# A change to a kernel

A Trainium2 kernel in raw Bass. Each change is traced through the code before it is run; then its result is given, and at the end why.

## The inputs

From the reference program:

~~~python
kernel_name = 'mk_vit_tower_d2_tok_img768_r4_ec25e6'
~~~

The reference program's inputs, by name, type and shape:

~~~text
x: float32 [16, 3, 96, 96]
L0_tok_ln1_g: float32 [768]
L0_tok_ln1_b: float32 [768]
L0_tok_W: float32 [768, 192]
L0_tok_b: float32 [192]
L0_tok_ln2_g: float32 [192]
L0_tok_ln2_b: float32 [192]
L0_tok_cls_token: float32 [192]
L0_tok_pos_embed: float32 [1, 37, 192]
L0_attn_log_slope: float32 [12]
L0_attn_Wq: float32 [192, 192]
L0_attn_Wk: float32 [192, 192]
L0_attn_Wv: float32 [192, 192]
L0_attn_Wo: float32 [192, 192]
L0_attn_Wg1: float32 [192, 16]
L0_attn_Wg2: float32 [16, 192]
L0_attn_ln_w: float32 [192]
L0_attn_ln_b: float32 [192]
L0_ffn_norm1_w: float32 [192]
L0_ffn_w_qkv: float32 [192, 1152]
L0_ffn_w_out: float32 [768, 192]
L0_ffn_norm2_w: float32 [192]
L0_ffn_w_router: float32 [192, 16]
L0_ffn_w_gate_up: float32 [16, 192, 768]
L0_ffn_w_down: float32 [16, 384, 192]
L1_attn_w_qkv: float32 [576, 192]
L1_attn_g_qkv: float32 [192]
L1_attn_w_proj: float32 [192, 192]
L1_attn_g_proj: float32 [192]
L1_ffn_gate_weight: float32 [8, 192]
L1_ffn_gate_bias: float32 [8]
L1_ffn_w1: float32 [8, 128, 192]
L1_ffn_w2: float32 [8, 192, 128]
L1_ffn_w3: float32 [8, 128, 192]
L1_ffn_sw1: float32 [128, 192]
L1_ffn_sw2: float32 [192, 128]
L1_ffn_sw3: float32 [128, 192]
~~~

## The kernel

This version passes the check below. Parts that the changes do not touch are left out, as marked.

~~~python
from contextlib import ExitStack
import numpy as np
import concourse.bass as bass
from concourse import mybir
ALU = mybir.AluOpType
ACT = mybir.ActivationFunctionType
AX = mybir.AxisListType
F32 = mybir.dt.float32
BF16 = mybir.dt.bfloat16
U32 = mybir.dt.uint32
IMAGES = 16
PATCHES = 36
SEQ = PATCHES + 1
PER_TILE = 3
ROWS = PER_TILE * SEQ
TILES = -(-IMAGES // PER_TILE)
GROUP = 3
GROUPS = TILES // GROUP
COLS = GROUP * ROWS
TOKENS = IMAGES * SEQ
PITCH = 112
PADDED = TILES * PITCH
E = 192
KH = E // 2
PD = 768
PCH = PD // 128
HEADS = 12
HD1 = E // HEADS
HD2 = 64
KV = 3
REP = HEADS // KV
EXPERTS0, FF0 = 16, 384
# ... lines 33 to 38 stand in the diff
ASSIGNED = 2 * TOKENS
BLOCKS = (ASSIGNED + EXPERTS0 * (BLOCK - 1)) // BLOCK
OVERFLOW = BLOCKS - EXPERTS0
# ... lines 42 to 48 stand in the diff
               ("id_high", 2 * TILES), ("id_low", 2 * TILES), ("spare", BLOCKS))
CONST_AT = {}
_at = 0
for _name, _width in CONST_PARTS:
# ... lines 53 to 66 left out
class Semaphores(dict):
    def __init__(self, nc, ctx):
        super().__init__()
        self.nc, self.ctx = nc, ctx
    def __missing__(self, name):
# ... lines 72 to 78 stand in the diff
        def sb(name, shape, dt=F32):
            return ctx.enter_context(nc.sbuf_tensor(name, shape, dt))
# ... lines 81 to 86 left out
        slope_all = sb("slope_sb", [PITCH, HEADS])
        slope_sb = slope_all[0:ROWS]
        ncol_sb = sb("norm_cols_sb", [128, 2, 2])
        wqk2_sb = sb("wqk2_sb", [128, 4, 3, 128])
# ... lines 91 to 97 stand in the diff
        gb_all = sb("gate_bias_sb", [PITCH, EXPERTS1])
        gb_sb = gb_all[0:ROWS]
        EARLY, LATER = 4, 5
        HELD = EARLY + LATER
        FULL = 2 * FF0
        def const(name, rows=128):
            at, width = CONST_AT[name]
            return c_sb[0:rows, at:at + width]
# ... lines 106 to 115 stand in the diff
        tern_scale = sb("tern_scale", [128, 2])
        area_a = sb("area_a", [128, TILES * PD])
        area_b = sb("area_b", [128, PCH * TILES * ROWS])
        area_c = sb("area_c", [128, 8 * TILES * ROWS])
        area_d = sb("area_d", [128, 12 * COLS])
# ... lines 121 to 147 left out
        x_t = sb("x_t", [128, 2, TILES * ROWS])
# ... lines 149 to 154 left out
        PB = 3
        area_e = sb("area_e", [128, 2 * PB * HEADS * ROWS])
        p_buf = part(area_e, 0, ROWS, "s p n", s=PB, p=HEADS, n=ROWS)
# ... lines 158 to 177 left out
        rsum = sb("rsum", [ROWS, TILES, HEADS])
# ... lines 179 to 181 left out
        lg = sb("lg", [ROWS, TILES, EXPERTS0])
# ... lines 183 to 201 left out
        rt = [sb(f"rt{n}", [ROWS, TILES, EXPERTS0]) for n in range(6)]
# ... lines 203 to 213 left out
        at_position = area_d[0:ROWS, 0:TILES * BLOCK].bitcast(BF16).rearrange("p (k n) -> p k n", k=2 * TILES)
        in_block = part(area_d, TILES * BLOCK, ROWS, "k n", k=2 * TILES, n=BLOCKS)
        block_id = area_d[0:ROWS, TILES * BLOCK + 2 * TILES * BLOCKS:TILES * BLOCK + 4 * TILES * BLOCKS].bitcast(
            BF16).rearrange("p (k a n) -> p k a n", k=2 * TILES, a=2)
# ... lines 218 to 226 stand in the diff
        dq = area_d[:, 0:TILES * ROWS]
        qk3 = qk1
        v3 = part(area_d, 6 * COLS, ROWS, "t h n", t=TILES, h=HEADS, n=HD1 + 1)
        v3_wide = part(area_d, 6 * COLS, ROWS, "n", n=TILES * HEADS * (HD1 + 1) + 32)
# ... lines 231 to 234 left out
        def by_tile(slot, width=E, rows=ROWS):
            return slot[:].rearrange("p b (s x) -> p (b s) x", s=2)[0:rows, 0:GROUP, 0:width]
        def tile_cols(t):
            return slice(t * ROWS, (t + 1) * ROWS)
        def group_tiles(g):
            return range(g * GROUP, (g + 1) * GROUP)
        def gt(g):
            return slice(g * GROUP, (g + 1) * GROUP)
        def gcols(g, n=COLS):
            return slice(g * COLS, g * COLS + n)
        def on_tiles(ap, n=GROUP):
            return ap.unsqueeze(1).to_broadcast([ap.shape[0], n, ap.shape[1]])
        def along(ap, n):
            return ap.unsqueeze(2).to_broadcast([ap.shape[0], ap.shape[1], n])
        slot_of = {}
# ... lines 250 to 262 left out
        def whole_tiles(g):
            at = g * COLS
# ... lines 265 to 268 left out
        block = ctx.enter_context(nc.Block())
        @block.tensor
        def _(pe):
            mm, tr = nc.tensor.matmul, nc.tensor.transpose
            def rows_to_columns(src, g, key, ready, *freed_by):
                slot = take(pe, key, *freed_by)
                for i, t in enumerate(group_tiles(g)):
                    at = slice(i * ROWS, (i + 1) * ROWS)
# ... lines 277 to 295 left out
            def packed_pairs(pairs, columns):
# ... lines 297 to 299 left out
                for outs, w in pairs:
                    for b in range(2):
                        half = slice(64 * b, 64 * b + 64)
                        last = mm(outs[b], w[half, 2, :], columns[half, 1, :], start=False, stop=True,
                                  skip_group_check=True)
# ... lines 305 to 359 left out
            def decay_values(t):
                slot = take(pe, ("decay_out", t), ("o1_gated", t + 1))
                pe.wait_ge(S["energy_decayed"], 2 * t + 2)
                for m in range(3):
                    for j in range(4):
                        at = t * E + (4 * m + j) * HD1
# ... lines 366 to 368 left out
            pe.wait_ge(S["v1_silu"], GROUPS)
            pe.wait_ge(S["v1_edge"], 1)
            pe.wait_ge(S["masks_made"], 1)
            def keep_warm(times, bank=None):
                if bank is None:
                    n = ring["uses"] % RING
                    for s, value in ring["freed"][n]:
                        pe.wait_ge(S[s], value)
                    bank = psum[n][:, 0, :]
                for _ in range(times):
                    mm(bank, ident_bf[:], ident_bf[:].unsqueeze(1).to_broadcast([128, 4, 128]), start=True, stop=True)
# ... lines 380 to 387 left out
            for t in range(TILES):
# ... lines 389 to 391 left out
                if t == GROUP + 2:
                    keep_warm(8, slot_of[("decay_out", t - 2)][:, 1, :])
# ... lines 394 to 400 stand in the diff
                n = 4 * g + u
                slot = take(pe, ("qk2", g, u), ("qk2_raw", n + 1))
                packed_pairs([((slot[:, 0, 0:COLS], slot[:, 1, 0:COLS]), wqk2_sb[:, u])],
                             x_t[:, :, gcols(g)]).then_inc(S["qk2_done"], 1)
# ... lines 405 to 411 left out
            for g in range(GROUPS):
# ... lines 413 to 416 left out
                pe.wait_ge(S["x_t_ready"], 2 + g + 1)
# ... lines 418 to 437 left out
            def turn_probs(base, t):
                for u, heads in enumerate((8, 4)):
                    n = base + t
                    slot = take(pe, ("probs_t", n, u), (f"probs_t_kept{u}", n + 1))
                    if base == 0:
                        pe.wait_ge(S["probs_scaled"], 2 * n + u + 1)
                    else:
                        pe.wait_ge(S["probs"], 2 * n + 2)
                    for i in range(heads):
                        last = tr(slot[0:ROWS, i // 4, (i % 4) * ROWS:(i % 4 + 1) * ROWS],
                                  p_buf[:, (TILES + n) % PB, 8 * u + i, :], ident[0:ROWS, 0:ROWS])
                    last.then_inc(S["probs_turned"], 1)
# ... lines 450 to 459 left out
            def project_out2(g):
                pe.wait_ge(S["o2_t_ready"], 3 * g + 3)
                slot = take(pe, ("attn2", g), ("hh_ready", g + 1))
                for i, t in enumerate(group_tiles(g)):
                    for c in range(6):
                        last = mm(by_tile(slot)[:, i, :], o2_t[:, c, tile_cols(t)], wout2_sb[:, c, :],
                                  start=(c == 0), stop=(c == 5))
                last.then_inc(S["attn2_done"], 1)
# ... lines 468 to 473 stand in the diff
                        keep_warm(5)
                    else:
                        keep_warm(4, slot_of[("probs_t", t - 2, 1)][:, 1, :])
# ... lines 477 to 497 left out
            def feed_up(k):
# ... lines 499 to 501 left out
                packed_pairs([([slot[:, part, 0:cols] for part in range(2)], w13_sb[:, order[n]])],
                             x_t[:, :, gcols(g, cols)]).then_inc(S["ff_up"], 1)
# ... lines 504 to 535 left out
            def run_blocks(when):
# ... lines 537 to 543 left out
                def block_up(n):
# ... lines 545 to 548 left out
                    for gate_or_up in range(2):
                        for m in range(FF0 // 128):
                            at = gate_or_up * FF0 + m * 128
                            mm(slot[:, gate_or_up, m * BLOCK:(m + 1) * BLOCK], w[:, at:at + 128], xb_t[:, n % 2, 0, :],
                               start=(m == 0), stop=False, skip_group_check=True)
                    for m in range(FF0 // 128):
                        at = FULL + m * 128
# ... lines 556 to 585 left out
            def turn_ints(g, n):
                pe.wait_ge(S["quantised"], n + 1)
                slot = take(pe, ("ints_t", n), ("ints_t_ready", n + 1))
                view = slot[:].bitcast(BF16)
                for c in range(2):
                    for i, t in enumerate(group_tiles(g)):
                        last = tr(view[0:KH, c, i * 112:i * 112 + ROWS], q_int[:, t, c * KH:(c + 1) * KH],
                                  ident_bf[0:ROWS, 0:ROWS])
                last.then_inc(S["ints_turned"], 1)
            def project_ints(g):
                turn_ints(g, g)
                slot = take(pe, ("dq", g), ("dq_ready", g + 1))
                for i, t in enumerate(group_tiles(g)):
                    pe.wait_ge(S["diag_ready"], t + 1)
                    last = mm(slot[:, 0, i * ROWS:(i + 1) * ROWS], ones[0:ROWS, :], diag[:, t % 2, :],
# ... lines 601 to 630 stand in the diff
                pe.wait_ge(S["probs_t_kept0"], n + 1)
                pe.wait_ge(S["probs_t_kept1"], n + 1)
                slot = take(pe, ("attend3", t), ("o3_columns", t + 1))
                for m in range(3):
                    for j in range(4):
                        p = 3 * j + m
                        at = (t * HEADS + 4 * m + j) * (HD1 + 1)
                        last = mm(slot[32 * j:32 * j + 32, 0, m * ROWS:(m + 1) * ROWS], v3_wide[:, at:at + 32],
                                  pt_buf[:, n % PB, p, :], start=True, stop=True)
                last.then_inc(S["attended"], 1)
# ... lines 641 to 646 left out
            def project_out3(g):
                pe.wait_ge(S["ints_t_ready"], 2 + g + 1)
                project_ints_rows(tern[:, :, 960:1152], g, ("attn3", g), "attn3_done", ("h3_ready", g + 1))
            def turn_ff_rows(g):
                pe.wait_ge(S["x_normed"], 6 + g + 1)
                rows_to_columns(xn, g, ("x4_t", g), "x_turned", ("x_t_ready", 4 + g + 1))
            def router_logits1(g):
# ... lines 654 to 707 stand in the diff
                if k in beside:
                    beside[k]()
                feed_down(k - 1)
        @block.sync
        def _(sp):
            def load(dst, src, sem):
                sp.dma_start(dst, src).then_inc(S[sem], 16)
# ... lines 715 to 731 left out
            load(ncol_sb[:], norm_cols, "norm_cols_loaded")
            load(wqk2_sb[:], wqk2, "w_attn2_loaded")
            load(wv2_sb[:], wv2, "w_attn2_loaded")
# ... lines 735 to 740 stand in the diff
            tail = (TILES - 1) * PITCH + TOKENS - (TILES - 1) * ROWS
# ... lines 742 to 748 left out
            def load_expert(b):
                sem = f"expert_loaded{b % HELD}"
                load(expert_up(b), w_gate_up[expert_of(b)], sem)
                load(expert_down(b), w_down[expert_of(b)], sem)
            sp.wait_ge(S["attn1_done"], GROUPS)
# ... lines 754 to 778 left out
            for g in range(GROUPS):
                for k in range(2):
                    at = k * PADDED + g * GROUP * PITCH
# ... lines 782 to 789 left out
            sp.wait_ge(S["stored"], 16 * (2 * GROUPS + 2))
        @block.gpsimd
        def _(pool):
# ... lines 793 to 811 left out
            nc.gpsimd.tensor_tensor(add_rows[:], add_rows[:], pos_sb[:], ALU.add).then_inc(S["embed_rows"], 1)
# ... lines 813 to 819 stand in the diff
                power(LN_EMBED, g)
                power(LN_H0, g)
            for g in range(GROUPS):
                pool.wait_ge(S["h0_ready"], g + 1)
                nc.gpsimd.tensor_tensor(h[1][:, gt(g), :], h[0][:, gt(g), :], on_tiles(re_sb[:, 4, :]),
                                        ALU.add).then_inc(S["h0_shifted"], 1)
# ... lines 826 to 828 left out
            for g in range(GROUPS):
                for u in range(4):
# ... lines 831 to 836 left out
                    for b in range(2):
                        last = nc.gpsimd.tensor_tensor(
                            rcos[:, n % 2, b, :].rearrange("p (i s) -> p i s", s=SEQ),
# ... lines 840 to 845 stand in the diff
                blocks = STAGES[when]
# ... lines 847 to 864 left out
            pool.wait_ge(S["rows_out"], 32 * GROUPS)
# ... lines 866 to 868 left out
            route_blocks("first")
            with pool.If(late):
                first_gathers("late")
                route_blocks("late")
            for g in range(GROUPS):
                power(RMS_TERN, g)
            for g in range(GROUPS):
                for norm in (RMS_PROJ, LN_H3):
                    power(norm, g)
        @block.scalar
        def _(act):
            fn = nc.scalar.activation
            act.wait_ge(S["ln1_loaded"], 16)
            for g in range(GROUPS):
                for u in range(PCH // 2):
                    act.wait_ge(S["patch_turned"], 3 * g + u + 1)
                    for b in ((1,) if g == 0 else (0, 1)):
                        c = 2 * u + b
                        fn(patch_t[:, c, gcols(g)], slot_of[("patch_t", g, u)][:, b, 0:COLS], ACT.Identity,
                           scale=ln1_sb[:, 0, c:c + 1], bias=ln1_sb[:, 1, c:c + 1]).then_inc(S["patch_t_act"], 1)
# ... lines 889 to 893 left out
            def columns(key, turned, n, g, dst, ready):
                act.wait_ge(S[turned], n)
                fn(dst[:, :, gcols(g)], slot_of[key][:, :, 0:COLS], ACT.Copy).then_inc(S[ready], 1)
            for g in range(GROUPS):
                columns(("x0_t", g), "x_turned", g + 1, g, x_t, "x_t_ready")
                for m in range(3):
                    act.wait_ge(S["qk1_done"], 3 * g + m + 1)
                    fn(qk1[:, :, m, gcols(g)], slot_of[("qk1", g, m)][:, :, 0:COLS], ACT.Silu).then_inc(S["qk1_silu"], 1)
                act.wait_ge(S["v1_done"], g + 1)
                fn(v1[:, gt(g), :], by_tile(slot_of[("v1", g)]), ACT.Silu).then_inc(S["v1_silu"], 1)
                act.wait_ge(S["g1_done"], g + 1)
                fn(g1_t[:, gcols(g)], slot_of[("g1", g)][0:KH, 0, 0:COLS], ACT.Copy).then_inc(S["g1_copied"], 1)
                for u, parts in enumerate((slice(0, 2), slice(2, 3))):
                    act.wait_ge(S["gate1_done"], 2 * g + u + 1)
                    fn(gate1[:, parts, gcols(g)], slot_of[("gate1", g, u)][:, 0:2 - u, 0:COLS], ACT.Tanh,
                       scale=0.5).then_inc(S["gate1_tanh"], 1)
            act.wait_ge(S["norm_cols_loaded"], 16)
            for g in range(GROUPS):
                act.wait_ge(S["x_turned"], 2 + g + 1)
                for c in range(2):
                    last = fn(x_t[:, c, gcols(g)], slot_of[("x1_t", g)][:, c, 0:COLS], ACT.Copy,
                              scale=ncol_sb[:, c, 0:1])
                last.then_inc(S["x_t_ready"], 1)
                for u in range(4):
# ... lines 918 to 922 left out
                    fn(raw[:, n % 2], slot_of[("qk2", g, u)][:, :, 0:COLS], ACT.Copy).then_inc(S["qk2_raw"], 1)
                act.wait_ge(S["v2_done"], g + 1)
                src = by_tile(slot_of[("v2", g)])
# ... lines 926 to 928 left out
            def exps(n, unit, heads, src):
                act.wait_ge(S["nmax_ready"], 2 * n + unit + 1)
                if n >= PB:
                    act.wait_ge(S["probs_turned"], 2 * (n - PB + 1))
                for i in range(heads):
                    at = 8 * unit + i
# ... lines 935 to 937 left out
            def turned_probs(n):
                act.wait_ge(S["probs_turned"], 2 * n + 2)
                if n >= PB:
                    act.wait_ge(S["attended"], n - PB + 1)
                fn(pt_buf[:, n % PB, 8:12, :], slot_of[("probs_t", n, 1)][0:ROWS, 0, 0:4 * ROWS].rearrange(
                    "p (i x) -> p i x", x=ROWS), ACT.Copy).then_inc(S["probs_t_kept1"], 1)
            def columns2(t):
                act.wait_ge(S["attended"], t + 1)
                for b, c in enumerate((slice(0, 4), slice(4, 6))):
                    heads = 4 - 2 * b
# ... lines 948 to 961 left out
            for g in range(GROUPS):
                act.wait_ge(S["x_turned"], 4 + g + 1)
                for c in range(2):
# ... lines 965 to 970 stand in the diff
                blocks = STAGES[when]
# ... lines 972 to 993 left out
            def silu(k):
# ... lines 995 to 998 left out
                fn(silu_buf[:, k % 2, 0:cols], slot_of[("ff", k)][:, 0, 0:cols], ACT.Silu).then_inc(S["ff_silu"], 1)
# ... lines 1000 to 1006 left out
            def scales_and_queries(g):
                int_columns(g, g)
                act.wait_ge(S["dq_done"], 3 * g + 3)
                fn(dq[:, gcols(g)], slot_of[("dq", g)][:, 0, 0:COLS], ACT.Copy).then_inc(S["dq_ready"], 1)
                for m in range(3):
                    act.wait_ge(S["qk3_done"], 3 * g + m + 1)
                    fn(qk3[:, 0, m, gcols(g)], slot_of[("qk3", g, m)][:, 0, 0:COLS], ACT.Copy).then_inc(S["q3_copied"], 1)
            def columns3(t):
                act.wait_ge(S["attended"], TILES + t + 1)
# ... lines 1016 to 1023 stand in the diff
                    act.wait_ge(S["below_max"], 2 * t + jp + 1)
                    p = p_buf[:, (TILES + n) % PB, 6 * jp:6 * jp + 6, :]
                    fn(p, p, ACT.Exp, scale=q_scale[:, t:t + 1]).then_inc(S["probs"], 1)
            def all_turned_probs(t):
                n = TILES + t
                act.wait_ge(S["probs_turned"], 2 * n + 1)
                act.wait_ge(S["attended"], n - PB + 1)
                fn(pt_buf[:, n % PB, 0:8, :].rearrange("p (b i) x -> p b (i x)", b=2),
                   slot_of[("probs_t", n, 0)][0:ROWS, :, 0:4 * ROWS], ACT.Copy).then_inc(S["probs_t_kept0"], 1)
                turned_probs(n)
            def sigmoids1(g):
# ... lines 1035 to 1053 stand in the diff
            columns3(4)
            all_turned_probs(5)
            columns3(5)
# ... lines 1057 to 1063 stand in the diff
                    beside[k]()
            act.wait_ge(S["ff_added"], GROUPS * UNITS)
# ... lines 1066 to 1069 left out
        def _(dve):
            v = nc.vector
            link = {"n": 0}
            def after(ins):
                link["n"] += 1
                ins.then_inc(S["dve_step"], 1)
                dve.wait_ge(S["dve_step"], link["n"])
            def statistics(norm, g, src, square=False, pieces=1, rms=None, plain=True, begun=0):
# ... lines 1078 to 1087 left out
                if square:
                    after(v.tensor_tensor(vt[:, norm, gt(g)], mv[:, norm, gt(g), 0], mv[:, norm, gt(g), 0], ALU.mult))
                    v.scalar_tensor_tensor(ve[:, norm, gt(g)], vt[:, norm, gt(g)], EPS[norm], mv[:, norm, gt(g), 1],
                                           ALU.add, ALU.add).then_inc(S["norm_var"], 1)
                if rms is not None:
                    v.tensor_scalar(ve[:, rms, gt(g)], mv[:, norm, gt(g), 1], 1.0 + EPS[rms], EPS[norm] * EPS[rms],
                                    ALU.mult, ALU.add).then_inc(S["norm_var"], 1)
                if not square and plain:
                    v.tensor_scalar(ve[:, norm, gt(g)], mv[:, norm, gt(g), 1], EPS[norm], None,
                                    ALU.add).then_inc(S["norm_var"], 1)
            def normalise(norm, g, dst, src, centre=True, rms=None):
                scale = norm if rms is None else rms
                dve.wait_ge(S["norm_rstd"], nth(scale, g))
# ... lines 1101 to 1186 left out
            def rotated(g, u):
# ... lines 1188 to 1197 left out
                v.tensor_tensor(qk2[:, 2 * u:2 * u + 2, gcols(g)], rsin[:, n % 2], rcos[:, n % 2],
                                ALU.add).then_inc(S["qk2_rotated"], 1)
# ... lines 1200 to 1209 left out
            def negative_max(n, unit, src, per):
                dve.wait_ge(S["score_done"], 2 * n + unit + 1)
                at = (8 if n < TILES else 6) * unit
                dst = nmax[:, n % TILES, at:at + 2 * per].rearrange("p (b i) -> p b i", b=2)
                return v.tensor_reduce(dst, src, AX.X, ALU.max, negate=True)
            def turned_probs(n):
                dve.wait_ge(S["probs_turned"], 2 * n + 1)
                if n >= PB:
# ... lines 1218 to 1238 stand in the diff
            for g in range(GROUPS):
                dve.wait_ge(S["attn2_done"], g + 1)
                v.tensor_tensor(hh[:, gt(g), :], by_tile(slot_of[("attn2", g)]), x2[:, gt(g), :],
                                ALU.add).then_inc(S["hh_ready"], 1)
# ... lines 1243 to 1246 left out
            for g in range(GROUPS):
                dve.wait_ge(S["logits0_done"], g + 1)
                v.tensor_copy(lg[:, gt(g), :], by_tile(slot_of[("logits0", g)], EXPERTS0)).then_inc(S["logits0_copied"], 1)
# ... lines 1250 to 1264 left out
            v.tensor_tensor(hot_bf[:, 0:TILES, :], hot[:, 0], hot[:, 1], ALU.add).then_inc(S["hot_ready"], 1)
# ... lines 1266 to 1437 left out
            def quantised_rows(g):
                dve.wait_ge(S["norm_rstd"], nth(RMS_TERN, g))
                quantise(g, g, rstd[:, RMS_TERN, gt(g)])
                v.tensor_scalar(q_scale[:, gt(g)], amax[:, gt(g), 3], HD1 ** -0.5, None, ALU.mult)
                for t in group_tiles(g):
                    if t >= 2:
# ... lines 1444 to 1461 stand in the diff
                    dve.wait_ge(S["probs_turned"], 2 * (n - PB + 1))
                for jp in range(2):
                    src = slot_of[("score3", t, jp)][0:ROWS, :, 0:COLS].rearrange("p b (i x) -> p b i x", x=ROWS)
                    after(negative_max(n, jp, src, 3))
                    heads = slice(6 * jp, 6 * jp + 6)
                    v.tensor_tensor(p_buf[:, (TILES + n) % PB, heads, :].rearrange("p (b i) x -> p b i x", b=2), src,
                                    nmax[:, t, heads].rearrange("p (b i) -> p b i", b=2).unsqueeze(3).to_broadcast(
                                        [ROWS, 2, 3, ROWS]), ALU.add).then_inc(S["below_max"], 1)
            def scaled3(t):
                dve.wait_ge(S["o3_turned"], t + 1)
                src = slot_of[("o3_rows", t)][0:ROWS, 0, 0:384].rearrange("p (i d) -> p i d", d=32)
                after(v.reciprocal(rsum[:, t, :], src[:, :, HD1]))
                v.tensor_tensor(o3[:, t, :].rearrange("p (i d) -> p i d", d=HD1), src[:, :, 0:HD1],
                                along(rsum[:, t, :], HD1), ALU.mult).then_inc(S["o3_scaled"], 1)
            h2_rows(0)
            quantised_rows(0)
# ... lines 1478 to 1487 stand in the diff
            def h3_rows(g):
                dve.wait_ge(S["attn3_done"], g + 1)
                src = by_tile(slot_of[("attn3", g)])
                for i, t in enumerate(group_tiles(g)):
                    last = v.scalar_tensor_tensor(h[3][:, t, :], src[:, i, :], amax[:, t, 3:4], h[2][:, t, :],
                                                  ALU.mult, ALU.add)
                last.then_inc(S["h3_ready"], 1)
                dve.wait_ge(S["h3_ready"], g + 1)
                statistics(LN_H3, g, h[3][:, gt(g), :])
# ... lines 1497 to 1500 left out
            def ff_rows(g):
                normalise(LN_H3, g, xn[:, gt(g), :], h[3][:, gt(g), :]).then_inc(S["x_normed"], 1)
            def two_largest(g, values, width, hot):
# ... lines 1504 to 1509 left out
                after(v.tensor_copy(top_f[:, gt(g)], top_i[:, gt(g), 0:2]))
                numbers = on_tiles(const("iota", ROWS)[:, 0:width])
# ... lines 1512 to 1524 stand in the diff
                in_group = chosen.rearrange("p t (g e) -> p t g e", e=2)
                v.tensor_copy(in_group[:, :, :, 0], hot8[:, :, 0:4])
                after(v.tensor_copy(in_group[:, :, :, 1], hot8[:, :, 0:4]))
# ... lines 1528 to 1535 stand in the diff
                after(v.tensor_tensor(comb1[:, gt(g)], chosen, along(rden[:, gt(g), 1], 8), ALU.mult))
# ... lines 1537 to 1563 stand in the diff
        at, width = CONST_AT[name]
        c[:value.shape[0], at:at + width] = value.reshape(value.shape[0], width)
    put("ident", np.eye(128))
    n = np.arange(128)
    put("swap", np.eye(128)[n ^ 1])
    r = np.arange(ROWS)
# ... lines 1570 to 1576 stand in the diff
    put("before", np.triu(np.ones((128, 128)), 1))
    e = np.arange(EXPERTS0)
    put("is_one", np.ones((128, EXPERTS0)))
# ... lines 1580 to 1592 left out
    angle = np.arange(SEQ, dtype=np.float32)[None, :] * inverse[(n % HD2) // 2][:, None]
    sign = np.where(n % 2 == 0, -1.0, 1.0)[:, None]
    share = np.array([HD2 ** -0.5, 1.0])[None, :, None]
# ... lines 1596 to 1601 stand in the diff
    from concourse.bass_utils import run_bass_kernel_spmd as _run
    a = {k: np.asarray(x) for k, x in inputs.items()}
    x = a["x"].reshape(IMAGES, 3, 6, 16, 6, 16).transpose(0, 2, 4, 1, 3, 5).reshape(IMAGES, PATCHES, PD)
# ... lines 1605 to 1624 left out
    wqk2 = np.stack([np.concatenate([qkv2[:, p], qkv2[:, q]], axis=1) for p, q in pair_heads], axis=1)
# ... lines 1626 to 1628 left out
    arrays = {
# ... lines 1630 to 1647 left out
        "wrouter0": folded(a["L0_ffn_w_router"]),
        "w_gate_up": np.concatenate([gate_up[:, 0:128], np.concatenate([gate_up[:, 128:E, 0:FF0], gate_up[:, 128:E, FF0:]],
                                                                       axis=1)], axis=2),
# ... lines 1651 to 1656 stand in the diff
        "w13": paired(np.concatenate([a["L1_ffn_w1"], a["L1_ffn_sw1"][None]]).transpose(2, 0, 1),
# ... lines 1658 to 1669 left out
~~~

## The check

Each version is built for the chip and then run in the instruction-level simulator with its race detector on. The run must end, and the outputs must be finite and agree with the reference within bounds. A version can fail by a data race, a semaphore race, a deadlock, NaN or inf, wrong values, a read of memory that it has not written, or a refusal by the build. The simulator fills memory that was never written with NaN and refuses most reads of bytes that still belong to an earlier tile.

## Change 1, to the kernel above

~~~diff
--- before.py
+++ after.py
@@ -33,6 +33,7 @@
 EXPERTS1, FF1 = 8, 128
 UNITS = EXPERTS1 + 1
 MASKED = -1e30
+APART = -2.0 ** 80
 MAGIC = 1.5 * 2.0 ** 23
 RING = 4
 BLOCK = 128
@@ -42,7 +43,7 @@
 MORE = -(-TOKENS // BLOCK) - 1
 SLOTS = BLOCKS * BLOCK
 STAGES = {"first": range(EXPERTS0 + 3), "late": range(EXPERTS0 + 3, BLOCKS)}
-CONST_PARTS = (("ident", 128), ("swap", 128), ("causal", ROWS), ("block", ROWS), ("ahead", ROWS),
+CONST_PARTS = (("ident", 128), ("swap", 128), ("causal", ROWS), ("ahead", ROWS),
                ("keep", ROWS), ("is_patch", 1), ("iota", EXPERTS0), ("cos", 2 * SEQ), ("sin", 2 * SEQ),
                ("before", 128), ("is_one", EXPERTS0), ("own_slot", EXPERTS0), ("over_slot", EXPERTS0), ("steps", MORE),
                ("block_no", OVERFLOW), ("position", BLOCK), ("block_at", BLOCKS),
@@ -72,7 +73,7 @@
         self[name] = self.ctx.enter_context(self.nc.semaphore(name))
         return self[name]
 def vit_tower(nc, consts, patches, w_patch, ln1_gb, rows_e, pos_rows, cls_rows, slopes, wqk1, wv1, wo1, wg1, wg2,
-              norm_cols, wqk2, wv2, wout2, wrouter0, w_gate_up, w_down, w_tern, g_tern, w_gate1, gate_bias,
+              norm_cols, wqk2, wv2, wout2, wrouter0, w_gate_up, w_down, w_tern, tern_masks, g_tern, w_gate1, gate_bias,
               w13, w2, out):
     with ExitStack() as ctx:
         S = Semaphores(nc, ctx)
@@ -91,7 +92,8 @@
         wv2_sb = sb("wv2_sb", [128, 2, E])
         wout2_sb = sb("wout2_sb", [128, 6, E])
         wr0_sb = sb("wr0_sb", [128, 2, EXPERTS0])
-        wt_sb = sb("w_tern_sb", [KH, 2, 5 * E + E])
+        wt_all = sb("w_tern_sb", [KH + PER_TILE, 2, 5 * E + E])
+        wt_sb = wt_all[0:KH]
         gt_all = sb("g_tern_sb", [PITCH, 2, E])
         gt_sb = gt_all[0:ROWS]
         wr1_sb = sb("wr1_sb", [128, 2, EXPERTS1])
@@ -106,10 +108,10 @@
         ident = const("ident")
         ident_bf = sb("ident_bf", [128, 128], BF16)
         causal_bf = sb("causal_bf", [ROWS, ROWS], BF16)
-        block_bf = sb("block_bf", [ROWS, ROWS], BF16)
         ones = sb("ones", [128, 128])
         half_neg = sb("half_neg", [ROWS, TILES])
-        tern = sb("tern", [KH, 2, 6 * E], BF16)
+        tern_all = sb("tern", [KH + PER_TILE, 2, 6 * E], BF16)
+        tern = tern_all[0:KH]
         tern_f = wt_sb
         tern_abs = sb("tern_abs", [KH, 2])
         tern_mean = sb("tern_mean", [128, 2])
@@ -218,9 +220,11 @@
         silu_buf = part(area_w, 0, 128, "s n", s=2, n=COLS)
         hid = part(area_w, 2 * COLS, 128, "s n", s=2, n=COLS)
         q_scale = sb("q_scale", [ROWS, TILES])
+        Q_AT = (EXPERTS1 + 1) * E + 2 * COLS
         amax = sb("amax", [ROWS, TILES, 4])
         q_int = xn[:, TILES // 2:, :].bitcast(BF16).rearrange("p a (b n) -> p (a b) n", n=E)
-        q_int_t = area_d[0:KH, 4 * COLS:6 * COLS].bitcast(BF16).rearrange("p (c n) -> p c n", c=2)
+        q_int_all = area_b[0:KH + PER_TILE, Q_AT:Q_AT + 2 * COLS].bitcast(BF16).rearrange("p (c n) -> p c n", c=2)
+        q_int_t = q_int_all[0:KH]
         qa = y0
         qb = z0
         diag = part(area_d, 6 * COLS + TILES * HEADS * (HD1 + 1) + 32, ROWS, "s n", s=2, n=ROWS)
@@ -394,7 +398,7 @@
                 energies(t)
                 if t:
                     decay_values(t - 1)
-            keep_warm(10, slot_of[("decay_out", TILES - 2)][:, 1, :])
+            keep_warm(20, slot_of[("decay_out", TILES - 2)][:, 1, :])
             decay_values(TILES - 1)
             pe.wait_ge(S["w_attn2_loaded"], 64)
             def project_qk2(g, u):
@@ -468,6 +472,8 @@
             for t in range(TILES):
                 pe.wait_ge(S["qk2_rotated"], 4 * (t // GROUP) + 4)
                 pe.wait_ge(S["v2_copied"], t // GROUP + 1)
+                if t == 2:
+                    keep_warm(10, slot_of[("probs_t", 0, 1)][:, 1, :])
                 masked_scores2(t)
                 if t >= 1:
                     if t == 1:
@@ -601,30 +607,27 @@
                               start=True, stop=True)
                     last.then_inc(S["dq_done"], 1)
                 pe.wait_ge(S["tern_ready"], 1)
+                pe.wait_ge(S["images_marked"], 1)
                 pe.wait_ge(S["ints_t_ready"], g + 1)
                 if g:
                     keep_warm(8, slot_of[("dq", g)][:, 1, :])
                 for m in range(3):
                     slot = take(pe, ("qk3", g, m), ("k3_scaled", 3 * g + m + 1), ("q3_copied", 3 * g + m + 1))
                     for b in range(2):
-                        for c in range(2):
-                            at = b * 384 + m * 128
-                            last = mm(slot[:, b, 0:COLS], tern[:, c, at:at + 128], q_int_t[:, c, gcols(g)],
-                                      start=(c == 0), stop=(c == 1))
+                        at = b * 384 + m * 128
+                        mm(slot[:, b, 0:COLS], tern_all[:, 0, at:at + 128], q_int_all[:, 0, gcols(g)], start=True, stop=False)
+                        last = mm(slot[:, b, 0:COLS], tern[:, 1, at:at + 128], q_int_t[:, 1, gcols(g)], start=False, stop=True)
                     last.then_inc(S["qk3_done"], 1)
                 project_ints_rows(tern[:, :, 768:960], g, ("v3", g), "v3_done", ("v3_scaled", g + 1))
-            def masked_scores3(t):
+            def scores3(t):
                 n = TILES + t
                 for jp in range(2):
                     slot = take(pe, ("score3", t, jp), ("below_max", 2 * t + jp + 1))
-                    for b in range(2):
-                        mm(slot[0:ROWS, b, 0:COLS], ident_bf[0:ROWS, 0:ROWS], on_tiles(block_bf[:], 3),
-                           start=True, stop=False, skip_group_check=True)
                     for m in range(3):
                         for b in range(2):
                             r = 32 * (2 * jp + b)
                             last = mm(slot[0:ROWS, b, m * ROWS:(m + 1) * ROWS], qk3[r:r + 32, 0, m, tile_cols(t)],
-                                      qk3[r:r + 32, 1, m, tile_cols(t)], start=False, stop=True, skip_group_check=True)
+                                      qk3[r:r + 32, 1, m, tile_cols(t)], start=(m == 0), stop=True, skip_group_check=True)
                     last.then_inc(S["score_done"], 1)
             def attend3(t):
                 n = TILES + t
@@ -654,54 +657,52 @@
                 pe.wait_ge(S["w_ff1_loaded"], 64)
                 pe.wait_ge(S["x_t_ready"], 4 + g + 1)
                 project_rows(x_t, wr1_sb, g, ("logits1", g), "logits1_done", ("logits1_sigmoid", g + 1))
-            keep_warm(75)
+            def scored(g):
+                pe.wait_ge(S["k3_scaled"], 3 * g + 3)
+                pe.wait_ge(S["q3_copied"], 3 * g + 3)
+                pe.wait_ge(S["v3_scaled"], g + 1)
+            keep_warm(78)
             project_ints(0)
             pe.wait_ge(S["q3_copied"], 1)
-            keep_warm(14, slot_of[("qk3", 0, 0)][:, 0, :])
-            pe.wait_ge(S["k3_scaled"], 3)
-            pe.wait_ge(S["q3_copied"], 3)
-            pe.wait_ge(S["v3_scaled"], 1)
-            masked_scores3(0)
+            keep_warm(17, slot_of[("qk3", 0, 0)][:, 0, :])
+            scored(0)
+            scores3(0)
+            keep_warm(4)
             project_ints(1)
-            masked_scores3(1)
+            scores3(1)
             turn_probs(TILES, 0)
-            masked_scores3(2)
+            scores3(2)
             turn_probs(TILES, 1)
+            scored(1)
+            scores3(3)
+            turn_probs(TILES, 2)
+            scores3(4)
             attend3(0)
-            pe.wait_ge(S["k3_scaled"], 6)
-            pe.wait_ge(S["q3_copied"], 6)
-            pe.wait_ge(S["v3_scaled"], 2)
-            masked_scores3(3)
-            turn_probs(TILES, 2)
             attend3(1)
+            attend3(2)
             turn_back3(0)
-            attend3(2)
             turn_back3(1)
-            keep_warm(3)
             turn_back3(2)
-            masked_scores3(4)
             turn_probs(TILES, 3)
-            keep_warm(4)
+            keep_warm(4, slot_of[("probs_t", TILES + 3, 1)][:, 1, :])
             attend3(3)
             turn_probs(TILES, 4)
+            scores3(5)
+            keep_warm(3)
+            turn_ints(0, 2)
+            keep_warm(3, slot_of[("probs_t", TILES + 4, 1)][:, 1, :])
+            project_out3(0)
+            attend3(4)
+            turn_probs(TILES, 5)
             turn_back3(3)
-            keep_warm(6)
-            turn_ints(0, 2)
-            masked_scores3(5)
-            attend3(4)
-            project_out3(0)
             turn_back3(4)
-            turn_probs(TILES, 5)
-            keep_warm(4)
             attend3(5)
+            turn_ff_rows(0)
             turn_back3(5)
-            keep_warm(6)
-            turn_ff_rows(0)
-            keep_warm(4)
             router_logits1(0)
             feed_up(0)
-            beside = {1: lambda: turn_ints(1, 3), 2: lambda: project_out3(1), 4: lambda: turn_ff_rows(1),
-                      5: lambda: router_logits1(1)}
+            beside = {1: lambda: turn_ints(1, 3), 3: lambda: project_out3(1), 5: lambda: turn_ff_rows(1),
+                      10: lambda: router_logits1(1)}
             for k in range(1, GROUPS * UNITS + 1):
                 if k < GROUPS * UNITS:
                     feed_up(k)
@@ -735,6 +736,7 @@
             load(wout2_sb[:], wout2.rearrange("(c p) n -> p c n", p=128), "w_attn2_loaded")
             load(wr0_sb[:], wrouter0, "w_attn2_loaded")
             load(wt_sb[:], w_tern.rearrange("(c p) n -> p c n", p=KH), "w_tern_loaded")
+            load(wt_all[KH:, :, 0:768], tern_masks, "tern_masks_loaded")
             load(gt_all[:], g_tern, "g_tern_loaded")
             load(wr1_sb[:], w_gate1, "w_ff1_loaded")
             load(gb_all[:], gate_bias, "w_ff1_loaded")
@@ -813,7 +815,6 @@
             pool.wait_ge(S["embed_rows"], 2)
             nc.gpsimd.tensor_tensor(add_rows[:], add_rows[:], cls_sb[:], ALU.add).then_inc(S["embed_rows"], 1)
             nc.gpsimd.tensor_copy(causal_bf[:], const("causal", ROWS))
-            nc.gpsimd.tensor_copy(block_bf[:], const("block", ROWS))
             nc.gpsimd.tensor_copy(before_bf[:], const("before"))
             nc.gpsimd.tensor_copy(ident_bf[:], ident).then_inc(S["masks_made"], 1)
             for g in range(GROUPS):
@@ -840,6 +841,15 @@
                             raw[:, n % 2, b, :].rearrange("p (i s) -> p i s", s=SEQ),
                             cos[:, u // 3, :].unsqueeze(1).to_broadcast([128, COLS // SEQ, SEQ]), ALU.mult)
                     last.then_inc(S["qk2_cos"], 1)
+            def scaled_probs(t, u):
+                pool.wait_ge(S["sums_inverted"], 2 * t + u + 1)
+                heads = slice(8 * u, 8 + 4 * u)
+                p = p_buf[:, t % PB, heads, :]
+                nc.gpsimd.tensor_tensor(p, p, along(rsum[:, t:t + 1, heads].rearrange("p t h -> p (t h)"), ROWS),
+                                        ALU.mult).then_inc(S["probs_scaled"], 1)
+            for t in range(TILES):
+                for u in range(2):
+                    scaled_probs(t, u)
             for g in range(GROUPS):
                 power(RMS_MOE, g)
             def gather(when, n):
@@ -965,6 +975,11 @@
                     last = fn(m_t[:, c, gcols(g)], slot_of[("m_t", g)][:, c, 0:COLS], ACT.Copy,
                               scale=ncol_sb[:, c, 1:2])
                 last.then_inc(S["m_t_ready"], 1)
+            act.wait_ge(S["tern_masks_loaded"], 16)
+            fn(tern_all[KH:, 0, 0:768], wt_all[KH:, 0, 0:768], ACT.Copy)
+            images = wt_all[KH:, 1, 0:ROWS]
+            fn(q_int_all[KH:, 0, :].rearrange("p (t n) -> p t n", t=TILES), on_tiles(images, TILES),
+               ACT.Copy).then_inc(S["images_marked"], 1)
             act.wait_ge(S["top0_ready"], 1)
             fn(pair_w[:, 1, :], rt[0][:, :, 1], ACT.Exp).then_inc(S["router_exp"], 1)
             def run_blocks(when):
@@ -1016,8 +1031,13 @@
                 if t >= 2:
                     act.wait_ge(S["o3_turned"], t - 1)
                 fn(o3_c[:, t % 2, :], slot_of[("attend3", t)][:, 0, 0:COLS], ACT.Copy).then_inc(S["o3_columns"], 1)
-            for g in range(GROUPS):
-                scales_and_queries(g)
+            def values3(g):
+                act.wait_ge(S["v3_done"], g + 1)
+                src = by_tile(slot_of[("v3", g)])
+                for i, t in enumerate(group_tiles(g)):
+                    last = fn(v3[:, t, :, 0:HD1], src[:, i, :].rearrange("p (k d) -> p k d", k=HEADS), ACT.Copy,
+                              scale=amax[:, t, 3:4])
+                last.then_inc(S["v3_scaled"], 1)
             def exps3(t):
                 n = TILES + t
                 for jp in range(2):
@@ -1035,19 +1055,23 @@
                 act.wait_ge(S["logits1_done"], g + 1)
                 fn(lg[:, gt(g), 0:EXPERTS1], by_tile(slot_of[("logits1", g)], EXPERTS1),
                    ACT.Sigmoid).then_inc(S["logits1_sigmoid"], 1)
+            scales_and_queries(0)
+            values3(0)
+            scales_and_queries(1)
             exps3(0)
+            values3(1)
             exps3(1)
             all_turned_probs(0)
             exps3(2)
             all_turned_probs(1)
+            all_turned_probs(2)
+            exps3(3)
             columns3(0)
-            exps3(3)
-            all_turned_probs(2)
             columns3(1)
+            exps3(4)
             columns3(2)
             all_turned_probs(3)
             columns3(3)
-            exps3(4)
             all_turned_probs(4)
             int_columns(2, 0)
             exps3(5)
@@ -1057,7 +1081,7 @@
             columns(("x4_t", 0), "x_turned", 7, 0, x_t, "x_t_ready")
             sigmoids1(0)
             beside = {1: lambda: int_columns(3, 1),
-                      4: lambda: columns(("x4_t", 1), "x_turned", 8, 1, x_t, "x_t_ready"), 5: lambda: sigmoids1(1)}
+                      5: lambda: columns(("x4_t", 1), "x_turned", 8, 1, x_t, "x_t_ready"), 10: lambda: sigmoids1(1)}
             for k in range(GROUPS * UNITS):
                 silu(k)
                 if k in beside:
@@ -1218,21 +1242,18 @@
                     dve.wait_ge(S["attended"], n - PB + 1)
                 v.tensor_copy(pt_buf[:, n % PB, 0:8, :].rearrange("p (b i) x -> p b (i x)", b=2),
                               slot_of[("probs_t", n, 0)][0:ROWS, :, 0:4 * ROWS]).then_inc(S["probs_t_kept0"], 1)
-            def scaled_probs(t, u):
+            def inverted_sums(t, u):
                 dve.wait_ge(S["probs"], 2 * t + u + 1)
                 heads = slice(8 * u, 8 + 4 * u)
-                after(v.reciprocal(rsum[:, t, heads], rsum[:, t, heads]))
-                p = p_buf[:, t % PB, heads, :]
-                v.tensor_tensor(p, p, along(rsum[:, t:t + 1, heads].rearrange("p t h -> p (t h)"), ROWS),
-                                ALU.mult).then_inc(S["probs_scaled"], 1)
+                v.reciprocal(rsum[:, t, heads], rsum[:, t, heads]).then_inc(S["sums_inverted"], 1)
             for t in range(TILES):
                 for u, per in enumerate((4, 2)):
                     src = slot_of[("score2", t, u)][0:ROWS, :, 0:per * ROWS].rearrange("p b (i x) -> p b i x", x=ROWS)
                     negative_max(t, u, src, per).then_inc(S["nmax_ready"], 1)
-                scaled_probs(t, 0)
                 if t >= 1:
                     turned_probs(t - 1)
-                scaled_probs(t, 1)
+                inverted_sums(t, 0)
+                inverted_sums(t, 1)
             turned_probs(TILES - 1)
             def moe_rows(g):
                 normalise(RMS_MOE, g, xr[:, gt(g), 0:E], hh[:, gt(g), :], centre=False).then_inc(S["x_normed"], 1)
@@ -1444,18 +1465,12 @@
                         dve.wait_ge(S["dq_done"], t - 1)
                     v.tensor_scalar(diag[:, t % 2, :], ident[0:ROWS, 0:ROWS], amax[:, t, 3:4], None,
                                     ALU.mult).then_inc(S["diag_ready"], 1)
-            def keys_and_values3(g):
+            def keys3(g):
                 dve.wait_ge(S["dq_ready"], g + 1)
                 for m in range(3):
                     dve.wait_ge(S["qk3_done"], 3 * g + m + 1)
                     v.tensor_tensor(qk3[:, 1, m, gcols(g)], slot_of[("qk3", g, m)][:, 1, 0:COLS], dq[:, gcols(g)],
                                     ALU.mult).then_inc(S["k3_scaled"], 1)
-                dve.wait_ge(S["v3_done"], g + 1)
-                src = by_tile(slot_of[("v3", g)])
-                for i, t in enumerate(group_tiles(g)):
-                    last = v.tensor_scalar(v3[:, t, :, 0:HD1], src[:, i, :].rearrange("p (k d) -> p k d", k=HEADS),
-                                           amax[:, t, 3:4], None, ALU.mult)
-                last.then_inc(S["v3_scaled"], 1)
             def below_max3(t):
                 n = TILES + t
                 if n >= PB:
@@ -1478,10 +1493,10 @@
             v.memset(v3[:, :, :, HD1:HD1 + 1], 1.0)
             v.memset(v3_wide[:, TILES * HEADS * (HD1 + 1):], 0.0)
             h2_rows(1)
-            keys_and_values3(0)
+            keys3(0)
             quantised_rows(1)
             below_max3(0)
-            keys_and_values3(1)
+            keys3(1)
             def quantised_projection(g):
                 dve.wait_ge(S["norm_rstd"], nth(RMS_PROJ, g))
                 quantise(g, 2 + g, rstd[:, RMS_PROJ, gt(g)])
@@ -1512,13 +1527,12 @@
                 v.tensor_tensor(hot, numbers, along(top_f[:, gt(g), 0], width), ALU.is_equal)
                 after(v.tensor_tensor(rt[3][:, gt(g), 0:width], numbers, along(top_f[:, gt(g), 1], width), ALU.is_equal))
                 after(v.tensor_tensor(hot, hot, rt[3][:, gt(g), 0:width], ALU.add))
-            def combine_weights(g):
+            def begin_weights(g):
                 dve.wait_ge(S["w_ff1_loaded"], 64)
                 dve.wait_ge(S["logits1_sigmoid"], g + 1)
-                score = lg[:, gt(g), 0:EXPERTS1]
                 biased, ranked, hot8, chosen, below = (rt[n][:, gt(g), 0:8] for n in (0, 1, 2, 4, 5))
                 v.memset(ranked, MASKED)
-                after(v.tensor_tensor(biased, score, on_tiles(gb_sb[:]), ALU.add))
+                after(v.tensor_tensor(biased, lg[:, gt(g), 0:EXPERTS1], on_tiles(gb_sb[:]), ALU.add))
                 pairs = biased.rearrange("p t (g e) -> p t g e", e=2)
                 after(v.tensor_tensor(ranked[:, :, 0:4], pairs[:, :, :, 0], pairs[:, :, :, 1], ALU.add))
                 two_largest(g, rt[1], 4, hot8[:, :, 0:4])
@@ -1528,8 +1542,10 @@
                 v.tensor_tensor(ranked, biased, chosen, ALU.mult)
                 after(v.tensor_scalar(below, chosen, -MASKED, MASKED, ALU.mult, ALU.add))
                 after(v.tensor_tensor(ranked, ranked, below, ALU.add))
+            def end_weights(g):
+                hot8, chosen = (rt[n][:, gt(g), 0:8] for n in (2, 4))
                 two_largest(g, rt[1], 8, hot8)
-                after(v.tensor_tensor(chosen, hot8, score, ALU.mult))
+                after(v.tensor_tensor(chosen, hot8, lg[:, gt(g), 0:EXPERTS1], ALU.mult))
                 after(v.tensor_reduce(rden[:, gt(g), 0:1], chosen, AX.X, ALU.add))
                 after(v.tensor_scalar(rden[:, gt(g), 0:1], rden[:, gt(g), 0:1], 1e-6, None, ALU.add))
                 after(v.reciprocal(rden[:, gt(g), 1:2], rden[:, gt(g), 0:1]))
@@ -1537,27 +1553,27 @@
             below_max3(1)
             below_max3(2)
             below_max3(3)
+            below_max3(4)
             for t in range(3):
                 scaled3(t)
             projection_statistics(0)
-            below_max3(4)
             quantised_projection(0)
-            scaled3(3)
             below_max3(5)
             h3_rows(0)
-            scaled3(4)
             ff_rows(0)
-            scaled3(5)
+            for t in range(3, TILES):
+                scaled3(t)
             projection_statistics(1)
-            beside = {0: lambda: quantised_projection(1), 1: lambda: combine_weights(0), 2: lambda: h3_rows(1),
-                      3: lambda: ff_rows(1), 5: lambda: combine_weights(1)}
+            quantised_projection(1)
+            beside = {0: lambda: begin_weights(0), 1: lambda: end_weights(0), 3: lambda: h3_rows(1), 4: lambda: ff_rows(1),
+                      10: lambda: begin_weights(1), 11: lambda: end_weights(1)}
             for k in range(GROUPS * UNITS + 1):
                 if k < GROUPS * UNITS:
                     hidden(k)
+                if k in beside:
+                    beside[k]()
                 if k:
                     add_expert(k - 1)
-                if k in beside:
-                    beside[k]()
 def constants():
     c = np.zeros((128, CONST_WIDTH), np.float32)
     def put(name, value):
@@ -1570,7 +1586,6 @@
     same = r[:, None] // SEQ == r[None, :] // SEQ
     back = r[:, None] - r[None, :]
     put("causal", np.where(same & (back >= 0), 0.0, MASKED))
-    put("block", np.where(same, 0.0, MASKED))
     put("ahead", np.where(same & (back <= 0), -back, 0))
     put("keep", 0.5 * (same & (back <= 0)))
     put("is_patch", (r % SEQ > 0).astype(np.float32)[:, None])
@@ -1596,6 +1611,15 @@
     put("cos", np.cos(angle)[:, None, :] * share)
     put("sin", (sign * np.sin(angle))[:, None, :] * share)
     return c
+def image_masks():
+    m = np.zeros((PER_TILE, 2, 768), np.float32)
+    heads = m[:, 0].reshape(PER_TILE, 2, HEADS, 32)
+    for n in range(PER_TILE):
+        heads[:, 0, :, HD1 + n] = APART
+        heads[n, 0, :, HD1 + n] = 0.0
+        heads[n, 1, :, HD1 + n] = 1.0
+        m[n, 1, n * SEQ:(n + 1) * SEQ] = 1.0
+    return m
 _OUT = (IMAGES, SEQ, E)
 def kernel(**inputs):
     import concourse.bacc as _bacc
@@ -1651,6 +1675,7 @@
         "w_down": a["L0_ffn_w_down"].reshape(EXPERTS0, 3, 128, E).transpose(0, 2, 1, 3),
         "w_tern": np.concatenate([padded_heads(qkv3[:, :E]).reshape(E, 384), padded_heads(qkv3[:, E:2 * E]).reshape(E, 384),
                                   qkv3[:, 2 * E:], a["L1_attn_w_proj"].T], axis=1),
+        "tern_masks": image_masks(),
         "g_tern": on_rows(np.stack([a["L1_attn_g_qkv"], a["L1_attn_g_proj"]])),
         "w_gate1": folded(a["L1_ffn_gate_weight"].T),
         "gate_bias": on_rows(a["L1_ffn_gate_bias"]),
~~~

### Trace

1. Hunks in order.
- Constants: `APART` added, `block` dropped.
- `wt_all` and `tern_all` become 99 partitions (KH = 96 plus 3); `block_bf` goes.
- `q_int_all` moves from `area_d` to `area_b[0:99, Q_AT:Q_AT+666]`.
- PE: more `keep_warm`; qk3 contracts 99 rows for c = 0; `scores3` loses the mask matmul; the phase 3 order changes.
- SP: loads `tern_masks`.
- Pool: takes `scaled_probs`; DVE keeps `inverted_sums`.
- ACT: marks images, takes `values3`, new order.
- DVE: `keys3`; weights split into begin and end; `beside` now runs before `add_expert`.
- Host: `image_masks`.

2. Do the mask values reproduce the old mask? `heads[:, 0, :, HD1+n] = APART`, then `heads[n, 0, :, HD1+n] = 0`, and `heads[n, 1, :, HD1+n] = 1`. Row 96+n of `q_int_all` is 1 on columns n*37 to n*37+36 of each tile. Query element 16+i is therefore 0 when the token is in image i and -2^80 otherwise. Key element 16+i is 1 in image i, then times `dq`. A same-image score gains exactly 0; another gains -2^80*dq. With dq near 1e-2 that is about -1e22, and the exponential gives 0. Even small scales on padding tokens leave it hugely negative and finite in fp32, and -2^80 is exact in bf16. Heads are 32 wide with 16 used, so 16 to 18 are free pad columns. The values hold.

3. Who writes partitions 96 to 98 before PE reads them? SP loads `wt_all[KH:, :, 0:768]`, shape [3, 2, 768], matching `tern_masks`. ACT waits `tern_masks_loaded` at 16, copies c = 0 to `tern_all`, then c = 1 columns 0:111 to `q_int_all[KH:, 0, :]`, 6*111 = 666 bf16, the full c = 0 half. `images_marked` follows on ACT's strict FIFO, and PE waits for it. Start partition 96 is a quadrant start. DVE writes only `tern` rows 0 to 95. The argument and array orders both put `tern_masks` after `w_tern`.

4. Does `q_int_all` fit? Q_AT = 9*192 + 666 = 2394, the end is 3060, and `area_b` has 6*666 = 3996. Who else holds columns 2394 to 3060 between the ACT mark and the last qk3? The mark follows `m_t_ready`, hence `attn2_done`, so attention 2 readers are finished. The other `area_b` views, expert weights included if any, are in omitted lines. The offset formula steps past 9*E plus 2*COLS, but nothing more is decidable.

5. Does the new start flag destroy partial sums? qk3: the first matmul per bank has `start=True` with K = 99, the second `start=False` with K = 96; each b has its own bank. `scores3`: for b, m = 0 starts and clears the bank; m = 1 writes columns 111 to 221 with clear bits and overwrites, as the Trainium skill's PSUM page states; m = 2 likewise. All write the same 111 partitions, no column is accumulated twice, and row tile b keeps its own bank. It closes.

6. Probabilities on Pool. DVE's reciprocal increments `sums_inverted` to 2t+u+1; Pool waits for that value, multiplies `p_buf` and `rsum` (all SBUF), and increments `probs_scaled`, which PE waits for at 2n+u+1. Could it lock? At t = 1 DVE does the maxima, then `turned_probs(0)`, whose PE transposes need Pool's t = 0 work. The t = 0 inverses were issued one trip earlier. The last trip behaves the same. `power(RMS_MOE)` waits behind all twelve on Pool, but attention 2 precedes MoE anyway.

7. `values3` on ACT. Is the ones column still ordered for PE? The DVE memsets of `v3` precede `keys3(0)`, and `scored(0)` waits `k3_scaled` 3. `amax` is written before `diag_ready`, on which `dq_done` and `v3_done` depend. Its rewrite in `quantised_projection(0)` follows `scaled3(2)`, which depends on `attended`, which depends on `v3_scaled`. `attend3(2)` at head 11 reads 32 columns from 35*17 = 595 to 626, past tile 2's end at 612, into tile 3. `scored(1)` waits `v3_scaled` 2 before any attend. It closes.

8. Ring of 4, numbering takes from `project_ints(0)`: ints0 0, dq 1, qk3 2-4, v3 5, s0 6-7, ints1 8, dq 9, qk3 10-12, v3 13, s1 14-15, p0 16-17, s2 18-19, p1 20-21, s3 22-23, p2 24-25, s4 26-27, attends 28-30, backs 31-33, p3 34-35, a3 36, p4 37-38, s5 39-40, ints2 41, attn3 42, a4 43, p5 44-45, backs 46-47, a5 48, x4 49, back 50, logits 51. Take 9 needs `v3_scaled` 1: ACT does `values3(0)` before group 1. DVE's `quantised_rows(1)` at t = 5 waits `dq_done` 4, reached with take 9, before take 10 needs `below_max`. Take 17 needs take 13: `values3(1)` follows `exps3(0)`, fine. Take 30 needs s4's `below_max`: `probs_turned` 16 exists from p1. Take 35 needs `scaled3(0)`, after `below_max3(4)`. Take 40 needs `columns3(3)`, with `o3_turned` 2 met. Take 42 needs `int_columns(2, 0)`, after `all_turned_probs(4)`. Take 46 needs `h3_rows(0)`, after `below_max3(5)`. Take 50 needs `scaled3(3)`, after `ff_rows(0)`. No cycle.

9. `keep_warm` banks. `probs_t` unit 1 uses only bank 0, so bank 1 is idle. The call after ints2 targets the slot of take 38, and the slot returns only at 42. qk3 (0, 0) bank 0 is used after `q3_copied` 1; the slot of take 2 returns at 6. At t = 2, `probs_t` (0, 1) exists from t = 1. No engine reads those banks then.

10. Feed-forward. Group 0: `end_weights(0)` at k = 1 precedes `add_expert(0)`. PE's `project_out3(1)` at k = 3 comes before `feed_down(2)`, and DVE's `h3_rows(1)` is at k = 3 before `add_expert(2)`, so it does not wait on that result. `ff_rows(1)` at k = 4 feeds x4 at k = 5, before unit 9 needs it. Does group 1's first add need weights? `add_expert(9)` runs at k = 10 between `begin_weights(1)` and `end_weights(1)`. The order list is omitted; the old code called `combine_weights(0)` at k = 1 only after `add_expert(0)`, so the first unit used no weights, presumably the shared one. `add_expert(10)` follows `end_weights(1)` at k = 11. It closes on that.

11. The forecast is a pass. The riskiest new access is ACT's early write of `q_int_all[KH:]` into `area_b`; `m_t_ready`'s chain closes the attention 2 side, and omitted views leave the remaining doubt. Of the other new reads, PE's reads of the marked partitions, of the ones column and into tile 3 are closed by `images_marked`, `k3_scaled` and `scored(1)`.

Verdict before the run: it passes the check (chance of passing: 70 in 100).

### Result

The version passed the check. It also gave the right result on a Trainium2 chip.

## Why change 1 passed

A near version failed with a data race:

~~~text
RaceCondition: Serialization hazard (Pool instruction with Q7 core 6 reading SBUF partitions 96-111 then Pool instruction with Q7 core 0 reading SBUF partitions 96-111): the earlier instruction completes at semaphore $226 >= 96 and engine Pool has only waited for $226 >= 80 when the current instruction issues; two Q7 cores both reading, or both writing, the same 16 SBUF partitions at the same time can corrupt data and hang the Pool engine (seen on trn2 hardware). Make the Pool engine wait for the earlier instruction's completion before it issues the current one.
Earlier instruction:
[cut]
~~~

From that version to this one:

~~~diff
--- before.py
+++ after.py
@@ -221,7 +221,8 @@
         hid = part(area_w, 2 * COLS, 128, "s n", s=2, n=COLS)
         q_scale = sb("q_scale", [ROWS, TILES])
+        Q_AT = (EXPERTS1 + 1) * E + 2 * COLS
         amax = sb("amax", [ROWS, TILES, 4])
         q_int = xn[:, TILES // 2:, :].bitcast(BF16).rearrange("p a (b n) -> p (a b) n", n=E)
-        q_int_all = area_d[0:KH + PER_TILE, 4 * COLS:6 * COLS].bitcast(BF16).rearrange("p (c n) -> p c n", c=2)
+        q_int_all = area_b[0:KH + PER_TILE, Q_AT:Q_AT + 2 * COLS].bitcast(BF16).rearrange("p (c n) -> p c n", c=2)
         q_int_t = q_int_all[0:KH]
         qa = y0
@@ -688,5 +689,5 @@
             turn_probs(TILES, 4)
             scores3(5)
-            keep_warm(3, slot_of[("attend3", 3)][:, 1, :])
+            keep_warm(3)
             turn_ints(0, 2)
             keep_warm(3, slot_of[("probs_t", TILES + 4, 1)][:, 1, :])
@@ -880,9 +881,4 @@
                 first_gathers("late")
                 route_blocks("late")
-            pool.wait_ge(S["tern_masks_loaded"], 16)
-            nc.gpsimd.tensor_copy(tern_all[KH:, 0, 0:768], wt_all[KH:, 0, 0:768])
-            images = wt_all[KH:, 1, 0:ROWS]
-            nc.gpsimd.tensor_copy(q_int_all[KH:, 0, :].rearrange("p (t n) -> p t n", t=TILES),
-                                  on_tiles(images, TILES)).then_inc(S["images_marked"], 1)
             for g in range(GROUPS):
                 power(RMS_TERN, g)
@@ -980,4 +976,9 @@
                               scale=ncol_sb[:, c, 1:2])
                 last.then_inc(S["m_t_ready"], 1)
+            act.wait_ge(S["tern_masks_loaded"], 16)
+            fn(tern_all[KH:, 0, 0:768], wt_all[KH:, 0, 0:768], ACT.Copy)
+            images = wt_all[KH:, 1, 0:ROWS]
+            fn(q_int_all[KH:, 0, :].rearrange("p (t n) -> p t n", t=TILES), on_tiles(images, TILES),
+               ACT.Copy).then_inc(S["images_marked"], 1)
             act.wait_ge(S["top0_ready"], 1)
             fn(pair_w[:, 1, :], rt[0][:, :, 1], ACT.Exp).then_inc(S["router_exp"], 1)
~~~

The place that could most easily have broken is the marking of partitions 96 to 98, which start at `KH` = 96. In the near version Pool wrote them with `nc.gpsimd.tensor_copy(tern_all[KH:, 0, 0:768], wt_all[KH:, 0, 0:768])` after the routing. By the message, a Pool operand's Q7 cores count from its start partition, so core 0 reads partitions 96-111. An earlier Pool instruction had core 6 on those partitions and completes at 96, while Pool had waited only for 80. The pair is likely one of these copies and a Pool DMA of the routing, since the two values differ by 16. Two cores reading the same 16 partitions unordered is the hazard. The deciding rule comes from the message.

Here `fn(tern_all[KH:, 0, 0:768], wt_all[KH:, 0, 0:768], ACT.Copy)` and the image copy run on ScalarE, so no Pool instruction starts at 96 for the marking. `images_marked` still gates PE.

The earlier mark also needs the new address. `block_id` holds `area_d` columns 1068 to 1368 on rows 0 to 110, and the old `q_int_all` began at 1332. Routing would likely overwrite marks set before it (not run). `Q_AT` in `area_b` avoids that overlap.

The trace in hindsight. Step 3 decided the operand side: it placed the marks on ACT, followed by `images_marked` and PE's wait. It did not consider the Q7 mapping that makes ACT matter, and step 4 did not ask what the old `area_d` place would have met. The recount agrees: 2394 to 3060 inside 3996, heads at 595 to 626, takes 0 to 51. Step 4 rested on left-out `area_b` views and step 3 on left-out `tern` writers. Step 9 rested on the left-out call that takes `probs_t` at t = 1. Step 10 guessed with "presumably the shared one". The simulator pass settles these doubts for that run, and the chip result agrees.

To carry over. When a compute instruction on a few high partitions is placed on Pool, count its Q7 cores from the operand's start partition and check the wait against earlier Pool instructions on those partitions. When such a write moves earlier, check which views share its bytes in between.
